# A change to a kernel

A Trainium2 kernel in Tile for eight cores. Each change is traced through the code before it is run; then its result is given, and at the end why.

## The inputs

From the reference program:

~~~python
kernel_name = 'mk_adaln_d1_jaxref_r8_479349'
_drawn_inputs = setup_float32
def setup_float32(seed: int=0):
    np.random.seed(seed)
    _w = jnp.asarray
    def _L0_attn_setup():
        import jax, jax.numpy as jnp
        import numpy as np
        B, S, H = (4, 256, 256)
        key = jax.random.key(0)
        k1, k2, k3 = jax.random.split(key, 3)
        xav_qkv = float(np.sqrt(6.0 / (H + 3 * H)))
        xav_out = float(np.sqrt(6.0 / (H + H)))
        return {'hidden_states': jax.random.normal(k1, (B, S, H), dtype=jnp.float32), 'w_qkv': jax.random.uniform(k2, (3 * H, H), minval=-xav_qkv, maxval=xav_qkv, dtype=jnp.float32), 'b_qkv': jnp.zeros((3 * H,), dtype=jnp.float32), 'w_out': jax.random.uniform(k3, (H, H), minval=-xav_out, maxval=xav_out, dtype=jnp.float32), 'b_out': jnp.zeros((H,), dtype=jnp.float32)}
    _L0_attn_in = _L0_attn_setup()
    def _L0_ffn_setup():
        import jax, jax.numpy as jnp
        import numpy as np
        GROUP_SIZE = 64
        def ternary_quant(w_fp32, g=GROUP_SIZE):
            w = w_fp32.astype(jnp.bfloat16)
            w_g = w.reshape(-1, g)
            scale = jnp.clip(jnp.mean(jnp.abs(w_g), axis=-1, keepdims=True), 1e-08, None)
            q = jnp.clip(jnp.round(w_g / scale), -1, 1)
            w_hat = (q * scale).reshape(w.shape)
            return w + jax.lax.stop_gradient(w_hat - w)
        def rms_norm(x):
            eps = jnp.finfo(x.dtype).eps.astype(jnp.float32)
            xf = x.astype(jnp.float32)
            inv = jax.lax.rsqrt(jnp.mean(xf * xf, axis=-1, keepdims=True) + eps)
            return (xf * inv).astype(x.dtype)
        key = jax.random.key(0)
        k1, k2, k3 = jax.random.split(key, 3)
        B, S, D = (2, 256, 256)
        H = 4 * D
        x = jax.random.normal(k1, (B, S, D), dtype=jnp.float32).astype(jnp.bfloat16)
        w_gate_up = jax.random.normal(k2, (2 * H, D), dtype=jnp.float32) * 0.02
        w_proj = jax.random.normal(k3, (D, H), dtype=jnp.float32) * 0.02
        return {'x': x, 'w_gate_up': w_gate_up, 'w_proj': w_proj}
    _L0_ffn_in = _L0_ffn_setup()
    _L0_c = _w((lambda *s: np.random.randn(*s).astype(np.float32) * 0.05)(2, 256))
    _L0_wmod = _w((lambda *s: np.random.randn(*s).astype(np.float32) * 0.05)(256, 6 * 256) * 256 ** (-0.5))
    _d = {'L0_attn_hidden_states': _L0_attn_in['hidden_states'], 'L0_attn_w_qkv': _L0_attn_in['w_qkv'], 'L0_attn_b_qkv': _L0_attn_in['b_qkv'], 'L0_attn_w_out': _L0_attn_in['w_out'], 'L0_attn_b_out': _L0_attn_in['b_out'], 'L0_ffn_w_gate_up': _L0_ffn_in['w_gate_up'], 'L0_ffn_w_proj': _L0_ffn_in['w_proj'], 'L0_c': _L0_c, 'L0_wmod': _L0_wmod}
    _x0 = _d['L0_attn_hidden_states']
    _d['L0_attn_hidden_states'] = jax.random.normal(jax.random.fold_in(jax.random.key(0), 1), (2, 512, 256), dtype=_x0.dtype)
    del _x0
    return _d
def setup_float32(seed=0):
    import zlib
    import numpy as np
    out = dict(_drawn_inputs(seed))
    spreads = {'L0_attn_b_qkv': (0.0, 0.333), 'L0_attn_b_out': (0.0, 0.338)}
    factors = {}
    for name, (base, spread) in spreads.items():
        noise = np.random.default_rng([zlib.crc32(name.encode()), seed]).standard_normal(out[name].shape)
        drawn = base * np.exp(spread * noise) if base else spread * noise
        out[name] = jnp.asarray(drawn.astype(out[name].dtype))
    for name, factor in factors.items():
        out[name] = (out[name] * factor).astype(out[name].dtype)
    return out
def setup_inputs():
    return {k: jnp.asarray(v).astype(jnp.bfloat16) for k, v in setup_float32(0).items()}
~~~

## The kernel

This version passes the check below.

~~~python
from contextlib import ExitStack
import concourse.bass as bass
from concourse import mybir
from concourse.libnrt import PhysicalAddress, get_dma_mask_from_physical, logical_to_physical_core_id
from concourse.masks import make_identity
BF = mybir.dt.bfloat16
F32 = mybir.dt.float32
I16 = mybir.dt.int16
ALU = mybir.AluOpType
AF = mybir.ActivationFunctionType
X = mybir.AxisListType.X
E = mybir.EngineType
def input_shard_spec():
    return {
        "L0_attn_hidden_states": ("core_a", None, None),
        "L0_c": ("core_a", None),
        "L0_ffn_w_gate_up": (("core_a", "core_b", "hbm"), None),
        "L0_ffn_w_proj": (None, ("core_a", "core_b", "hbm")),
    }
def kernel(tc, ins, outs):
    nc = tc.nc
    x, c = ins["L0_attn_hidden_states"], ins["L0_c"]
    wqkv, bqkv = ins["L0_attn_w_qkv"], ins["L0_attn_b_qkv"]
    wout, bout = ins["L0_attn_w_out"], ins["L0_attn_b_out"]
    wgu, wpj, wmod = ins["L0_ffn_w_gate_up"], ins["L0_ffn_w_proj"], ins["L0_wmod"]
    out = outs[0]
    T, V_, S_, G_, Y_ = nc.tensor, nc.vector, nc.scalar, nc.gpsimd, nc.sync
    with (
        tc.sbuf_pool(name="sb", bufs=1) as sb,
        tc.psum_pool(name="ps", bufs=1) as pp,
        ExitStack() as gather,
    ):
        def bank(b, dt=F32):
            return pp.tile([128, 512 if dt == F32 else 1024], dt, name="b%d" % b, tag="b%d" % b)
        def t(shape, dt, name):
            return sb.tile(shape, dt, name=name)
        x_all = t([128, 4, 256], BF, "x_all")
        wn = t([128, 768], BF, "wn")
        cT = t([128, 2], BF, "cT")
        wm = [t([128, 2, w], BF, "wm%d" % i) for i, w in enumerate((512, 256, 768))]
        wq = t([128, 6, 256], BF, "wq")
        wo = t([128, 2, 256], BF, "wo")
        brow = t([8, 128], BF, "brow")
        bq = t([128, 8], BF, "bq")
        ident = t([128, 128], BF, "ident")
        ones = t([128, 128], BF, "ones")
        epst = t([128, 2], F32, "epst")
        bones = t([128, 128], BF, "bones")
        c0011 = t([128, 6], F32, "c0011")
        dmy = t([128, 512], BF, "dmy")
        dps = [bank(7)]
        def warm(n, w=512):
            for _ in range(n):
                T.matmul(dps[0][:, 0:w], lhsT=dmy[:, 0:128], rhs=dmy[:, 0:w], start=True, stop=True)
        yn = t([128, 3, 256], BF, "yn")
        yf = t([128, 4, 256], BF, "yf")
        wmr = wmod[:, :].rearrange("(k p) n -> p k n", p=128)
        wqr = wqkv[:, :].rearrange("(j p) d -> p j d", p=128)
        xr = x[0, :, :].rearrange("(t p) d -> p t d", p=128)
        with tc.manual_schedule(engines={E.PE, E.DVE, E.Activation, E.Pool, E.SP}):
            Y_.dma_start(out=x_all[:, 0:2, :], in_=xr[:, 0:2, :])
            S_.dma_start(out=x_all[:, 2:4, :], in_=xr[:, 2:4, :])
            Y_.dma_start(out=cT[:], in_=c[0, :].rearrange("(k p) -> p k", p=128))
            S_.dma_start(out=wq[:, 0:4, :], in_=wqr[:, 0:4, :])
            Y_.dma_start(out=wm[0][:], in_=wmr[:, :, 0:512])
            Y_.dma_start(out=wm[1][:], in_=wmr[:, :, 512:768])
            Y_.dma_start(out=wn[:, 0:512].rearrange("p (a d) -> p a d", a=2), in_=wgu[:, :].rearrange("(a p) d -> p a d", p=128))
            Y_.dma_start(out=wo[:], in_=wout[:, :].rearrange("(j p) d -> p j d", p=128))
            Y_.dma_start(out=wq[:, 4:6, :], in_=wqr[:, 4:6, :])
            Y_.dma_start(out=wn[:, 512:768].rearrange("p (a d) -> p a d", a=2), in_=wpj[:, :].rearrange("(a p) d -> p a d", p=128))
            Y_.dma_start(out=wm[2][:], in_=wmr[:, :, 768:1536])
            S_.preload_act_table_set("natural_log_exp_and_others")
            V_.memset(dmy[:], 0.0)
            V_.memset(ones[:], 1.0)
            V_.memset(bones[:], 0.0)
            V_.memset(bones[0:64, 0:64], 1.0)
            V_.memset(bones[64:128, 64:128], 1.0)
            V_.memset(yn[:], 0.0)
            V_.memset(c0011[:], 0.0)
            V_.memset(c0011[:, 2:4], 1.0)
            make_identity(nc, ident[:])
            G_.dma_start(out=brow[0:6, :], in_=bqkv[:].rearrange("(k p) -> k p", p=128))
            G_.dma_start(out=brow[6:8, :], in_=bout[:].rearrange("(k p) -> k p", p=128))
            G_.memset(epst[:, 0:1], 1e-5)
            G_.memset(epst[:, 1:2], 1.1920928955078125e-07)
            G_.memset(yf[:], 0.0)
            pid_pe = T.partition_id()
            warm(5)
            st = t([128, 4, 6], F32, "st")
            mv = t([128, 2, 2], F32, "mv")
            mv23 = [t([128, 2], F32, "mv%d" % i) for i in (2, 3)]
            rs = [t([128, w], F32, "rs%d" % i) for i, w in enumerate((2, 1, 1))]
            rl = t([128, 2], F32, "rl")
            rl23 = [t([128, 1], F32, "rl%d" % i) for i in (2, 3)]
            n1 = t([128, 4, 256], BF, "n1")
            ce = t([128, 2], F32, "ce")
            sc = t([128, 2], BF, "sc")
            V_.bn_stats(st[:, 0, :], x_all[:, 0, :])
            V_.bn_stats(st[:, 1, :], x_all[:, 1, :])
            V_.bn_aggr(mv[:, 0, :], st[:, 0, :])
            V_.bn_aggr(mv[:, 1, :], st[:, 1, :])
            S_.activation(ce[:], cT[:], AF.Exp, scale=-1.0)
            S_.activation(ce[:], ce[:], AF.Ln, bias=1.0)
            S_.activation(rl[:, 0:2], mv[:, 0:2, 1], AF.Ln, bias=epst[:, 0:1])
            S_.activation(ce[:], ce[:], AF.Exp, scale=-1.0)
            S_.activation(rs[0][:], rl[:, 0:2], AF.Exp, scale=-0.5)
            G_.tensor_tensor(sc[:], ce[:], cT[:], ALU.mult)
            V_.bn_stats(st[:, 2, :], x_all[:, 2, :])
            V_.bn_stats(st[:, 3, :], x_all[:, 3, :])
            V_.bn_aggr(mv23[0][:], st[:, 2, :])
            V_.bn_aggr(mv23[1][:], st[:, 3, :])
            for i in range(2):
                S_.activation(rl23[i][:], mv23[i][:, 1:2], AF.Ln, bias=epst[:, 0:1])
            for i in range(2):
                S_.activation(rs[1 + i][:], rl23[i][:], AF.Exp, scale=-0.5)
            upb = bank(1, BF)
            T.transpose(upb[:, 0:8], brow[:, :], ident[0:8, 0:8])
            ap_ = bank(0)
            for m in range(2):
                for k in range(2):
                    T.matmul(ap_[:, m * 256:(m + 1) * 256], lhsT=wq[:, k, m * 128:(m + 1) * 128], rhs=wq[:, 2 + k, :], start=k == 0, stop=k == 1)
            As = t([128, 2, 256], BF, "As")
            S_.copy(As[:], ap_[:].rearrange("p (m d) -> p m d", m=2))
            tp, tpo = bank(2, BF), [bank(3, BF), bank(6, BF)]
            for i in range(4):
                if i == 2:
                    V_.tensor_copy(bq[:], upb[:, 0:8])
                V_.tensor_scalar(n1[:, i, :], x_all[:, i, :], mv[:, i, 0:1] if i < 2 else mv23[i - 2][:, 0:1], rs[0][:, i:i + 1] if i < 2 else rs[i - 1][:], ALU.subtract, ALU.mult)
            def ntr(i):
                for k in range(2):
                    T.transpose(tp[:, k * 512 + i * 128:k * 512 + (i + 1) * 128], n1[:, i, k * 128:(k + 1) * 128], ident[:])
            md = [t([128, 4], F32, "md0"), t([128, 6], F32, "md1")]
            gs = [t([128, 2], F32, "gs%d" % b) for b in range(2)]
            gm = [t([128, 2], F32, "gm%d" % b) for b in range(2)]
            gg = [t([128, 2], F32, "gg0"), t([128, 2], BF, "gg1")]
            ugs = t([128, 2], F32, "ugs")
            c16 = t([128, 2], F32, "c16")
            sab = t([128, 2], BF, "sab")
            def mod(dst, w, n):
                for j in range(n):
                    for k in range(2):
                        T.matmul(dst[:, j:j + 1], lhsT=w[:, k, j * 128:(j + 1) * 128], rhs=sc[:, k:k + 1], start=k == 0, stop=k == 1)
            def sh(b, k):
                return md[b][:, k:k + 1]
            def scl(b, k):
                return md[b][:, 2 + k:3 + k]
            def gate(b, raw):
                G_.tensor_scalar(gs[b][:], raw, 0.0, 0.5, ALU.is_ge, ALU.subtract)
                G_.tensor_tensor(gm[b][:], raw, gs[b][:], ALU.mult)
                G_.tensor_scalar(gm[b][:], gm[b][:], 0.125, 4.0, ALU.max, ALU.mult)
                G_.tensor_tensor(gg[b][:], gs[b][:], gm[b][:], ALU.mult)
            ntr(0)
            ntr(1)
            mp0 = bank(4)
            mod(mp0, wm[0], 4)
            for k in range(2):
                T.transpose(tpo[k][:, 0:128], n1[:].rearrange("p t d -> p (t d)")[:, bass.ds((pid_pe % 4) * 256 + k * 128, 128)], ident[:])
            up_ = bank(1)
            for m in range(2):
                for k in range(2):
                    T.matmul(up_[:, m:m + 1], lhsT=wq[:, 2 + k, m * 128:(m + 1) * 128], rhs=bq[:, k:k + 1], start=k == 0, stop=k == 1)
            ug = bank(5)
            mod(ug, wm[1], 2)
            ntr(2)
            ntr(3)
            hq = [t([128, 128], BF, "hq%d" % k) for k in range(2)]
            V_.tensor_tensor(md[0][:], mp0[:, 0:4], c0011[:, 0:4], ALU.add)
            V_.tensor_scalar(hq[0][:], tpo[0][:, 0:128], scl(0, 0), sh(0, 0), ALU.mult, ALU.add)
            S_.activation(hq[1][:], tpo[1][:, 0:128], AF.Identity, scale=scl(0, 1), bias=sh(0, 1))
            G_.tensor_copy(sab[:], md[0][:, 0:2])
            V_.tensor_copy(gg[0][:], ug[:, 0:2])
            V_.tensor_scalar(c16[:], md[0][:, 2:4], 0.0625, None, ALU.mult)
            V_.tensor_scalar(gs[0][:], gg[0][:], 0.0, 2.0, ALU.is_ge, ALU.mult)
            V_.scalar_tensor_tensor(gm[0][:], gg[0][:], -1.0, gg[0][:], ALU.mult, ALU.max)
            V_.tensor_copy(ugs[:], up_[:, 0:2])
            V_.tensor_scalar(gm[0][:], gm[0][:], 0.25, None, ALU.max)
            nT = [t([128, 512], BF, "nT%d" % k) for k in range(2)]
            for k in range(2):
                S_.copy(nT[k][:], tp[:, k * 512:(k + 1) * 512])
            qp = [bank(0), bank(5)]
            for m in range(2):
                for k in range(2):
                    T.matmul(qp[m][:, 0:128], lhsT=As[:, k, m * 128:(m + 1) * 128], rhs=hq[k][:], start=k == 0, stop=k == 1)
            qT = [t([128, 128], BF, "qT%d" % m) for m in range(2)]
            V_.scalar_tensor_tensor(gg[0][:], gs[0][:], -1.0, gm[0][:], ALU.add, ALU.mult)
            V_.tensor_scalar(qT[0][:], qp[0][:, 0:128], ugs[:, 0:1], c16[:, 0:1], ALU.add, ALU.mult)
            V_.tensor_scalar(qT[1][:], qp[1][:, 0:128], ugs[:, 1:2], c16[:, 1:2], ALU.add, ALU.mult)
            dga = [t([128, 128], BF, "dga%d" % k) for k in range(2)]
            for k in range(2):
                V_.tensor_scalar(dga[k][:], ident[:], gg[0][:, k:k + 1], None, ALU.mult)
            absw = [t([128, w], BF, "absw%d" % i) for i, w in enumerate((512, 256))]
            sgn = [t([128, w], BF, "sgn%d" % i) for i, w in enumerate((512, 256))]
            sT = [t([128, w], BF, "sT%d" % i) for i, w in enumerate((512, 256))]
            cmp = [t([128, 256], BF, "cmp%d" % i) for i in range(3)]
            wsh = [t([128, 256], BF, "wsh%d" % i) for i in range(3)]
            sS = [t([128, 256], BF, "sS%d" % i) for i in range(3)]
            hv = [slice(0, 256), slice(256, 512)]
            tqg = bank(6, BF)
            for a in range(2):
                for k in range(2):
                    T.transpose(tqg[:, a * 256 + k * 128:a * 256 + (k + 1) * 128], wn[:, a * 256 + k * 128:a * 256 + (k + 1) * 128], ident[:])
            S_.activation(absw[0][:], tqg[:, 0:512], AF.Abs)
            S_.activation(sgn[0][:], tqg[:, 0:512], AF.Sign)
            sp_ = bank(3)
            for k in range(2):
                T.matmul(sp_[:], lhsT=qT[k][:], rhs=nT[k][:], start=k == 0, stop=k == 1)
            wtp = bank(1)
            for j in range(2):
                for k in range(2):
                    T.matmul(wtp[:, k * 256 + j * 128:k * 256 + (j + 1) * 128], lhsT=wo[:, j, k * 128:(k + 1) * 128], rhs=dga[j][:], start=True, stop=True)
            ssg = bank(2)
            T.matmul(ssg[:], lhsT=bones[:], rhs=absw[0][:], start=True, stop=True)
            nm = t([128, 1], F32, "nm")
            V_.tensor_reduce(nm[:], sp_[:], X, ALU.max, negate=True)
            V_.tensor_scalar(sT[0][:], ssg[:], 1.0 / 64, 1e-8, ALU.mult, ALU.max)
            for a in range(2):
                V_.scalar_tensor_tensor(cmp[a][:], sT[0][:, hv[a]], 0.5, absw[0][:, hv[a]], ALU.mult, ALU.is_lt)
            G_.tensor_tensor(sS[0][:], sT[0][:, hv[0]], sgn[0][:, hv[0]], ALU.mult)
            woT = t([128, 2, 256], BF, "woT")
            S_.copy(woT[:], wtp[:].rearrange("p (k o) -> p k o", k=2))
            tq2 = bank(5, BF)
            for a in range(2):
                T.transpose(tq2[:, a * 128:(a + 1) * 128], wn[:, 512 + a * 128:512 + (a + 1) * 128], ident[:])
            mp1 = bank(7)
            mod(mp1, wm[2], 6)
            bb = bank(6)
            T.matmul(bb[:, 0:256], lhsT=ident[:], rhs=x_all[:].rearrange("p t d -> p (t d)")[:, bass.ds((pid_pe % 4) * 256, 256)], start=True, stop=False)
            for k in range(2):
                T.matmul(bb[:, k * 128:(k + 1) * 128], lhsT=bq[:, 6 + k:7 + k].broadcast_to([128, 128]), rhs=dga[k][:], start=False, stop=False)
            bp_ = bank(0)
            def bmm(m):
                for k in range(2):
                    T.matmul(bp_[:, m * 256:(m + 1) * 256], lhsT=wq[:, 4 + k, m * 128:(m + 1) * 128], rhs=woT[:, k, :], start=k == 0, stop=k == 1)
            Bs = t([128, 2, 256], BF, "Bs")
            P = [t([128, 256], BF, "P%d" % h) for h in range(2)]
            PT = [t([128, 256], BF, "PT%d" % h) for h in range(2)]
            ptp = [bank(1, BF), bank(4, BF)]
            def ptr(h):
                for i in range(2):
                    T.transpose(ptp[h][:, i * 128:(i + 1) * 128], P[h][:, i * 128:(i + 1) * 128], ident[:])
            for h in range(2):
                S_.activation(P[h][:], sp_[:, h * 256:(h + 1) * 256], AF.Exp, bias=nm[:])
            bmm(0)
            ptr(0)
            bmm(1)
            ptr(1)
            S_.copy(PT[0][:], ptp[0][:, 0:256])
            V_.tensor_copy(PT[1][:], ptp[1][:, 0:256])
            S_.copy(Bs[:], bp_[:].rearrange("p (m d) -> p m d", m=2))
            S_.activation(absw[1][:], tq2[:, 0:256], AF.Abs)
            V_.tensor_tensor(wsh[0][:], cmp[0][:], sS[0][:], ALU.mult)
            wallg = [t([128, 8, 256], BF, "wallg%d" % a) for a in range(2)]
            wallp = t([128, 8, 256], BF, "wallp")
            cc = gather.enter_context(tc.collective(replica_groups=[list(range(8))], shared_outs=[wallg[0][:], wallg[1][:], wallp[:]], sems=3))
            def spread(i, dst):
                return cc.remote_dma_broadcast_einops(dst[:], wsh[i][:], remote_sem=cc.sems[i], repeat="R p f -> S p R f")
            incs = [spread(0, wallg[0])]
            V_.tensor_tensor(sS[1][:], sT[0][:, hv[1]], sgn[0][:, hv[1]], ALU.mult)
            V_.tensor_tensor(md[1][:], mp1[:, 0:6], c0011[:], ALU.add)
            ct = [bank(2), bank(3)]
            def ctm(h, c_):
                for i in (2 * h, 2 * h + 1):
                    T.matmul(ct[c_][:, 0:128], lhsT=n1[:, i, c_ * 128:(c_ + 1) * 128], rhs=PT[h][:, (i % 2) * 128:(i % 2 + 1) * 128], start=i == 0, stop=i == 3)
            for k in range(2):
                T.matmul(bb[:, 0:256], lhsT=bq[:, 4 + k:5 + k].broadcast_to([128, 128]), rhs=woT[:, k, :], start=False, stop=False)
            ctm(0, 0)
            ctm(0, 1)
            ctm(1, 0)
            ctm(1, 1)
            ss2 = bank(1)
            T.matmul(ss2[:, 0:256], lhsT=bones[:], rhs=absw[1][:], start=True, stop=True)
            for k in range(2):
                T.matmul(bb[:, 0:256], lhsT=sab[:, k:k + 1].broadcast_to([128, 128]), rhs=Bs[:, k, :], start=False, stop=k == 1)
            cT_ = [t([128, 128], BF, "cT_%d" % k) for k in range(2)]
            V_.tensor_scalar(cT_[0][:], ct[0][:, 0:128], scl(0, 0), None, ALU.mult)
            S_.activation(cT_[1][:], ct[1][:, 0:128], AF.Copy, scale=scl(0, 1))
            V_.tensor_tensor(wsh[1][:], cmp[1][:], sS[1][:], ALU.mult)
            incs.append(spread(1, wallg[1]))
            gate(1, md[1][:, 4:6])
            op_ = bank(0)
            for k in range(2):
                T.matmul(op_[:, 0:256], lhsT=cT_[k][:], rhs=Bs[:, k, :], start=k == 0, stop=k == 1)
            rp = bank(4)
            for i in range(4):
                T.matmul(rp[:, 0:1], lhsT=PT[i // 2][:, (i % 2) * 128:(i % 2 + 1) * 128], rhs=ones[:, 0:1], start=i == 0, stop=i == 3)
            xb = t([128, 256], F32, "xb")
            S_.copy(xb[:], bb[:, 0:256])
            S_.activation(sgn[1][:], tq2[:, 0:256], AF.Sign)
            rsum = t([128, 1], F32, "rsum")
            V_.tensor_scalar(sT[1][:], ss2[:, 0:256], 1.0 / 64, 1e-8, ALU.mult, ALU.max)
            G_.tensor_tensor(sS[2][:], sT[1][:], sgn[1][:], ALU.mult)
            V_.reciprocal(rsum[:], rp[:, 0:1])
            x2 = t([128, 256], F32, "x2")
            V_.scalar_tensor_tensor(x2[:], op_[:, 0:256], rsum[:], xb[:], ALU.mult, ALU.add)
            st2 = t([128, 6], F32, "st2")
            mv2 = t([128, 2], F32, "mv2")
            rs2 = t([128, 1], F32, "rs2")
            S_.preload_act_table_set("abs_reciprocal_sqrt_and_small")
            gbp = bank(3)
            for k in range(2):
                T.matmul(gbp[:, k * 128:(k + 1) * 128], lhsT=gg[1][:, k:k + 1].broadcast_to([128, 128]), rhs=ident[:], start=True, stop=True)
            GB = t([128, 256], F32, "GB")
            V_.bn_stats(st2[:], x2[:])
            V_.bn_aggr(mv2[:], st2[:])
            S_.activation(rs2[:], mv2[:, 1:2], AF.Abs_reciprocal_sqrt, bias=epst[:, 0:1])
            S_.copy(GB[:], gbp[:, 0:256])
            S_.preload_act_table_set("silu_and_others")
            n2 = [t([128, 128], BF, "n2%d" % k) for k in range(2)]
            V_.scalar_tensor_tensor(cmp[2][:], sT[1][:], 0.5, absw[1][:], ALU.mult, ALU.is_lt)
            for k in range(2):
                V_.tensor_scalar(n2[k][:], x2[:, k * 128:(k + 1) * 128], mv2[:, 0:1], rs2[:], ALU.subtract, ALU.mult)
            V_.tensor_tensor(wsh[2][:], cmp[2][:], sS[2][:], ALU.mult)
            incs.append(spread(2, wallp))
            dps[0] = bank(7)
            warm(4)
            t2 = [bank(2, BF), bank(4, BF)]
            for k in range(2):
                T.transpose(t2[k][:, 0:128], n2[k][:], ident[:])
            h2T = [t([128, 128], BF, "h2T%d" % k) for k in range(2)]
            for k in range(2):
                V_.tensor_scalar(h2T[k][:], t2[k][:, 0:128], scl(1, k), sh(1, k), ALU.mult, ALU.add)
            for i, w in enumerate((*wallg, wallp)):
                cc.wait_inc(cc.sems[i], incs[i], acquire=[w[:]])
            gather.close()
            hid = [t([128, 2, 128], BF, "hid%d" % q) for q in range(4)]
            sg = [t([128, 2, 128], F32, "sg%d" % q) for q in range(4)]
            def gu(base, q, b):
                pt = bank(b)
                for i in range(2):
                    for k in range(2):
                        T.matmul(pt[:, i * 128:(i + 1) * 128], lhsT=wallg[q // 2][:, base + 2 * (q % 2) + i, k * 128:(k + 1) * 128], rhs=h2T[k][:], start=k == 0, stop=k == 1)
                return pt
            def pv(z):
                return z[:, 0:256].rearrange("p (j t) -> p j t", j=2)
            hsq = [t([128, 2, 128], BF, "hsq%d" % q) for q in range(4)]
            def mul(q, up):
                V_.tensor_tensor(hid[q][:], sg[q][:], pv(up), ALU.mult)
            def silu(q, gp):
                S_.activation(sg[q][:], pv(gp), AF.Silu)
            g0, u0 = gu(0, 0, 0), gu(4, 0, 1)
            silu(0, g0)
            mul(0, u0)
            g1, u1 = gu(0, 1, 3), gu(4, 1, 5)
            silu(1, g1)
            mul(1, u1)
            for q in (0, 1):
                G_.tensor_tensor(hsq[q][:], hid[q][:], hid[q][:], ALU.mult)
            g2, g3 = gu(0, 2, 6), gu(0, 3, 7)
            silu(2, g2)
            silu(3, g3)
            u2, u3 = gu(4, 2, 0), gu(4, 3, 1)
            V_.tensor_tensor(hid[2][:], sg[2][:], pv(u2), ALU.mult)
            V_.tensor_tensor(hid[3][:], sg[3][:], pv(u3), ALU.mult)
            for q in (2, 3):
                V_.tensor_tensor(hsq[q][:], hid[q][:], hid[q][:], ALU.mult)
            S_.preload_act_table_set("abs_reciprocal_sqrt_and_small")
            yy, ssp = bank(4), bank(2)
            def sumsq(q):
                for j in range(2):
                    T.matmul(ssp[:, 0:1], lhsT=hsq[q][:, j, :], rhs=ones[:, 0:1], start=q + j == 0, stop=q + j == 4)
            def ymm(q):
                for j in range(2):
                    T.matmul(yy[:, 0:256], lhsT=hid[q][:, j, :], rhs=wallp[:, 2 * (2 * (q % 2) + j) + q // 2, :], start=q + j == 0, stop=q + j == 4)
            ymm(0)
            ymm(1)
            ymm(2)
            sumsq(0)
            sumsq(1)
            ymm(3)
            sumsq(2)
            sumsq(3)
            rr = t([128, 1], F32, "rr")
            S_.activation(rr[:], ssp[:, 0:1], AF.Abs_reciprocal_sqrt, bias=epst[:, 1:2], scale=1.0 / 1024)
            yt = t([128, 256], F32, "yt")
            V_.tensor_tensor(yt[:], yy[:, 0:256], GB[:], ALU.mult)
            yo = t([128, 256], BF, "yo")
            V_.scalar_tensor_tensor(yo[:], yt[:], rr[:], x2[:], ALU.mult, ALU.add)
        outr = out[:, :, :].rearrange("b (r p) d -> b p r d", p=128)
        nc.sync.dma_start(out=outr[0][:, 0, :], in_=yo[:])
        with tc.collective(replica_groups=[list(range(8))], shared_outs=[yn[:], yf[:]], sems=2) as cc:
            sn, sf = cc.sems
            for arm in tc.SwitchCoreId([E.Pool], n=256):
                rank = arm.logical % 8
                phys = [logical_to_physical_core_id(arm.logical - rank + r, arm.node_id_4, trn_type="TRN2") for r in range(8)]
                masks = [get_dma_mask_from_physical(p, phys[0]) for p in phys]
                to = PhysicalAddress.from_phys(phys[0], node_id=arm.node_id_4)
                to = dict(pid=to.pnc, routing_id=to.rid, dma_engine_mask=masks[rank])
                if 0 < rank < 4:
                    cc.remote_dma(yn[:, rank - 1, :], yo[:], remote_sem=sn, **to)
                elif rank >= 4:
                    cc.remote_dma(yf[:, rank - 4, :], yo[:], remote_sem=sf, **to)
                if rank == 0:
                    cc.wait_entry_barrier(synchronizes=[yn[:], yf[:]])
                    cc.wait_inc(sn, sum(bin(m).count("1") for m in masks[1:4]), acquire=[yn[:]])
                    cc.wait_inc(sf, sum(bin(m).count("1") for m in masks[4:8]), acquire=[yf[:]])
        nc.sync.dma_start(out=outr[0][:, 1:4, :], in_=yn[:])
        nc.sync.dma_start(out=outr[1], in_=yf[:])
~~~

## The check

Each version is built for the chip and then run in the instruction-level simulator with its race detector on. The run must end, and the outputs must be finite and agree with the reference within bounds. A version can fail by a data race, a semaphore race, a deadlock, NaN or inf, wrong values, a read of memory that it has not written, or a refusal by the build. The simulator fills memory that was never written with NaN and refuses most reads of bytes that still belong to an earlier tile. Tile gives a tile its slot at its first write; tiles of one tag take their slots in the order in which the code first writes them, while other ready work may be reordered; a deadlock over slots is found when the kernel is built.

## Change 1, to the kernel above

~~~diff
--- before.py
+++ after.py
@@ -114,7 +114,6 @@
             for i in range(2):
                 S_.activation(rs[1 + i][:], rl23[i][:], AF.Exp, scale=-0.5)
             upb = bank(1, BF)
-            T.transpose(upb[:, 0:8], brow[:, :], ident[0:8, 0:8])
             ap_ = bank(0)
             for m in range(2):
                 for k in range(2):
@@ -123,12 +122,11 @@
             S_.copy(As[:], ap_[:].rearrange("p (m d) -> p m d", m=2))
             tp, tpo = bank(2, BF), [bank(3, BF), bank(6, BF)]
             for i in range(4):
-                if i == 2:
-                    V_.tensor_copy(bq[:], upb[:, 0:8])
                 V_.tensor_scalar(n1[:, i, :], x_all[:, i, :], mv[:, i, 0:1] if i < 2 else mv23[i - 2][:, 0:1], rs[0][:, i:i + 1] if i < 2 else rs[i - 1][:], ALU.subtract, ALU.mult)
             def ntr(i):
                 for k in range(2):
                     T.transpose(tp[:, k * 512 + i * 128:k * 512 + (i + 1) * 128], n1[:, i, k * 128:(k + 1) * 128], ident[:])
+            V_.tensor_copy(bq[:], upb[:, 0:8])
             md = [t([128, 4], F32, "md0"), t([128, 6], F32, "md1")]
             gs = [t([128, 2], F32, "gs%d" % b) for b in range(2)]
             gm = [t([128, 2], F32, "gm%d" % b) for b in range(2)]
@@ -149,20 +147,21 @@
                 G_.tensor_tensor(gm[b][:], raw, gs[b][:], ALU.mult)
                 G_.tensor_scalar(gm[b][:], gm[b][:], 0.125, 4.0, ALU.max, ALU.mult)
                 G_.tensor_tensor(gg[b][:], gs[b][:], gm[b][:], ALU.mult)
+            mp0 = bank(4)
+            T.transpose(upb[:, 0:8], brow[:, :], ident[0:8, 0:8])
+            mod(mp0, wm[0], 4)
             ntr(0)
             ntr(1)
-            mp0 = bank(4)
-            mod(mp0, wm[0], 4)
             for k in range(2):
                 T.transpose(tpo[k][:, 0:128], n1[:].rearrange("p t d -> p (t d)")[:, bass.ds((pid_pe % 4) * 256 + k * 128, 128)], ident[:])
+            ug = bank(5)
+            ntr(2)
+            ntr(3)
+            mod(ug, wm[1], 2)
             up_ = bank(1)
             for m in range(2):
                 for k in range(2):
                     T.matmul(up_[:, m:m + 1], lhsT=wq[:, 2 + k, m * 128:(m + 1) * 128], rhs=bq[:, k:k + 1], start=k == 0, stop=k == 1)
-            ug = bank(5)
-            mod(ug, wm[1], 2)
-            ntr(2)
-            ntr(3)
             hq = [t([128, 128], BF, "hq%d" % k) for k in range(2)]
             V_.tensor_tensor(md[0][:], mp0[:, 0:4], c0011[:, 0:4], ALU.add)
             V_.tensor_scalar(hq[0][:], tpo[0][:, 0:128], scl(0, 0), sh(0, 0), ALU.mult, ALU.add)
@@ -182,8 +181,8 @@
                 for k in range(2):
                     T.matmul(qp[m][:, 0:128], lhsT=As[:, k, m * 128:(m + 1) * 128], rhs=hq[k][:], start=k == 0, stop=k == 1)
             qT = [t([128, 128], BF, "qT%d" % m) for m in range(2)]
+            V_.tensor_scalar(qT[0][:], qp[0][:, 0:128], ugs[:, 0:1], c16[:, 0:1], ALU.add, ALU.mult)
             V_.scalar_tensor_tensor(gg[0][:], gs[0][:], -1.0, gm[0][:], ALU.add, ALU.mult)
-            V_.tensor_scalar(qT[0][:], qp[0][:, 0:128], ugs[:, 0:1], c16[:, 0:1], ALU.add, ALU.mult)
             V_.tensor_scalar(qT[1][:], qp[1][:, 0:128], ugs[:, 1:2], c16[:, 1:2], ALU.add, ALU.mult)
             dga = [t([128, 128], BF, "dga%d" % k) for k in range(2)]
             for k in range(2):
@@ -246,8 +245,8 @@
             ptr(1)
             S_.copy(PT[0][:], ptp[0][:, 0:256])
             V_.tensor_copy(PT[1][:], ptp[1][:, 0:256])
+            S_.activation(absw[1][:], tq2[:, 0:256], AF.Abs)
             S_.copy(Bs[:], bp_[:].rearrange("p (m d) -> p m d", m=2))
-            S_.activation(absw[1][:], tq2[:, 0:256], AF.Abs)
             V_.tensor_tensor(wsh[0][:], cmp[0][:], sS[0][:], ALU.mult)
             wallg = [t([128, 8, 256], BF, "wallg%d" % a) for a in range(2)]
             wallp = t([128, 8, 256], BF, "wallp")
@@ -269,27 +268,29 @@
             ctm(1, 1)
             ss2 = bank(1)
             T.matmul(ss2[:, 0:256], lhsT=bones[:], rhs=absw[1][:], start=True, stop=True)
+            rp = bank(4)
+            for i in range(4):
+                T.matmul(rp[:, 0:1], lhsT=PT[i // 2][:, (i % 2) * 128:(i % 2 + 1) * 128], rhs=ones[:, 0:1], start=i == 0, stop=i == 3)
             for k in range(2):
                 T.matmul(bb[:, 0:256], lhsT=sab[:, k:k + 1].broadcast_to([128, 128]), rhs=Bs[:, k, :], start=False, stop=k == 1)
             cT_ = [t([128, 128], BF, "cT_%d" % k) for k in range(2)]
             V_.tensor_scalar(cT_[0][:], ct[0][:, 0:128], scl(0, 0), None, ALU.mult)
             S_.activation(cT_[1][:], ct[1][:, 0:128], AF.Copy, scale=scl(0, 1))
+            rsum = t([128, 1], F32, "rsum")
+            S_.activation(sgn[1][:], tq2[:, 0:256], AF.Sign)
+            V_.reciprocal(rsum[:], rp[:, 0:1])
             V_.tensor_tensor(wsh[1][:], cmp[1][:], sS[1][:], ALU.mult)
             incs.append(spread(1, wallg[1]))
             gate(1, md[1][:, 4:6])
             op_ = bank(0)
             for k in range(2):
                 T.matmul(op_[:, 0:256], lhsT=cT_[k][:], rhs=Bs[:, k, :], start=k == 0, stop=k == 1)
-            rp = bank(4)
-            for i in range(4):
-                T.matmul(rp[:, 0:1], lhsT=PT[i // 2][:, (i % 2) * 128:(i % 2 + 1) * 128], rhs=ones[:, 0:1], start=i == 0, stop=i == 3)
+            dps[0] = bank(7)
+            warm(3)
             xb = t([128, 256], F32, "xb")
             S_.copy(xb[:], bb[:, 0:256])
-            S_.activation(sgn[1][:], tq2[:, 0:256], AF.Sign)
-            rsum = t([128, 1], F32, "rsum")
             V_.tensor_scalar(sT[1][:], ss2[:, 0:256], 1.0 / 64, 1e-8, ALU.mult, ALU.max)
             G_.tensor_tensor(sS[2][:], sT[1][:], sgn[1][:], ALU.mult)
-            V_.reciprocal(rsum[:], rp[:, 0:1])
             x2 = t([128, 256], F32, "x2")
             V_.scalar_tensor_tensor(x2[:], op_[:, 0:256], rsum[:], xb[:], ALU.mult, ALU.add)
             st2 = t([128, 6], F32, "st2")
@@ -311,8 +312,7 @@
                 V_.tensor_scalar(n2[k][:], x2[:, k * 128:(k + 1) * 128], mv2[:, 0:1], rs2[:], ALU.subtract, ALU.mult)
             V_.tensor_tensor(wsh[2][:], cmp[2][:], sS[2][:], ALU.mult)
             incs.append(spread(2, wallp))
-            dps[0] = bank(7)
-            warm(4)
+            warm(5)
             t2 = [bank(2, BF), bank(4, BF)]
             for k in range(2):
                 T.transpose(t2[k][:, 0:128], n2[k][:], ident[:])
~~~

### Trace

1. The hunks in order.
   - a: removes `T.transpose(upb[:, 0:8], brow[:, :], ident[0:8, 0:8])` from its place after `upb = bank(1, BF)` (tag b1).
   - b: takes `V_.tensor_copy(bq[:], upb[:, 0:8])` out of the `n1` loop (it ran at `i == 2`) and puts it after the definition of `ntr`.
   - c: puts the transpose into `upb` after `mp0 = bank(4)`; `mod(mp0, ...)` goes before `ntr(0)`; `ntr(2)`, `ntr(3)` and `mod(ug, ...)` go before the `up_` matmuls (b1).
   - d: swaps `qT[0]` and the last `gg[0]` on VectorE.
   - e: swaps `Bs` and `absw[1]` on ScalarE.
   - f: moves the `rp` group (b4), `rsum` and `sgn[1]` up; adds `dps[0] = bank(7)` and `warm(3)` after `op_`.
   - g: the later `dps[0] = bank(7)` goes and `warm(4)` becomes `warm(5)`.

2. Hunks a to c, code order around `upb`. The new text runs `upb = bank(1, BF)`, the four `ap_` matmuls, the `As` copy, the four `n1` operations, `def ntr`, then `V_.tensor_copy(bq[:], upb[:, 0:8])`. After that come the definitions of `mod`, `sh`, `scl` and `gate`, which issue nothing, then `mp0 = bank(4)`, and only then `T.transpose(upb[:, 0:8], ...)`. The read is therefore traced ahead of the write.

3. Does anything else write `upb[:, 0:8]` before that copy? The tile is made by `bank(1, BF)`; `bank` only calls `pp.tile`, which writes nothing. Up to the copy, PE writes `dps[0]` (bank 7, five warm matmuls) and `ap_` (bank 0). The `tp` and `tpo` tiles (banks 2, 3, 6) are created but not yet written. No earlier tile of tag b1 exists. So the 128 by 8 bf16 values have no producer when the copy is recorded.

4. Could the engines' independence rescue it, with VectorE simply arriving after PE? Dependencies come from the access history in the order the code is traced. A read followed by a write gives a write-after-read edge: the transpose waits for the copy, not the reverse. The copy has no PE wait for this data. Moreover `upb` takes its slot at its first write, and that write now follows the read, so the copy names a tile which has not yet been given any bytes. The first trip through this code meets it, on every core, since no branch encloses it.

5. What would the bytes hold? PSUM that was never written, which the simulator fills with NaN and whose written-bits it follows. `bq` would go on to the `up_` matmuls (`rhs=bq[:, k:k + 1]`), to `bb` through `bq[:, 6 + k:7 + k]`, and to `ugs`. NaN downstream would be a consequence, later than the read itself.

6. Rest of hunk c. `ug` (b5) is the first b5 tile, written by `mod(ug, wm[1], 2)` and read by `gg[0]` before `qp[1]` takes b5. `mp0` needs `sc`, which comes from GpSimd with no dependence on these transposes. `n1` is complete before `ntr` and the `tpo` transposes. Those orders hold.

7. Hunk d: does `qT[0]` need `gg[0]`? It reads `qp[0]`, `ugs`, `c16`; all are written earlier on VectorE or by PE, and `dga` still follows `gg[0]`. Closed. Hunk e: `absw[1]` reads `tq2` (b5), `Bs` reads `bp_` (b0); the two are independent, and both remain ahead of `ss2` and the `sab` matmuls.

8. Hunk f: `rp` takes b4 after `ptp[1]`, whose reader `V_.tensor_copy(PT[1][:], ...)` is earlier in the code; its four trips i = 0, 1, 2, 3 use `PT[0], PT[0], PT[1], PT[1]`, start at 0 and stop at 3. `V_.reciprocal` follows those matmuls. `sgn[1]` still reads `tq2` before `u1` claims b5.

9. Does `warm(3)` overwrite live `mp1` in b7? `md[1]` reads `mp1` earlier in the code, so the new b7 tile waits for that VectorE read. `warm(5)` then rewrites the same dummy tile on PE; the Trainium skill's PSUM page says matmuls start and complete in program order. `g3` takes b7 after both.

10. The moves in hunks d to g close. The one in a to c does not: `bq` is copied from `upb` ahead of the transpose that fills it, on every schedule. The expected first failure is a read of never-written PSUM, reported at that copy. NaN further on is the less likely first sign, and a slot cycle between the copy and the late first write is a smaller possibility.

Verdict before the run: it reads memory that it has not written, or goes out of bounds (chance of passing: 3 in 100).

### Result

The version read memory that it had not written, or went out of bounds.

~~~text
concourse.bass_interp.WorkerFailure: Worker process crashed during simulation: 1 (exit code 1), 2 (exit code 1), 3 (exit code 1), 4 (exit code 1), 5 (exit code 1), 6 (exit code 1), 7 (exit code 1), 8 (exit code 1)
Worker 1 raised RuntimeError: Attempt to read data for psum tensor b1_188 (id: 2) accessed memory that's uninitialized
(The other workers' errors are in this exception's `raised`, and on stderr.)
~~~

## Trying a fix

Steps 2 and 3 found it: `b1_188`, read uninitialized by worker 1, fits `upb`, tag b1, at `V_.tensor_copy(bq[:], upb[:, 0:8])`. The copy must follow the transpose in the code; placed right behind it, both keep the changed PE and VectorE orders.

~~~diff
--- before.py
+++ after.py
@@ -127,5 +127,4 @@
                 for k in range(2):
                     T.transpose(tp[:, k * 512 + i * 128:k * 512 + (i + 1) * 128], n1[:, i, k * 128:(k + 1) * 128], ident[:])
-            V_.tensor_copy(bq[:], upb[:, 0:8])
             md = [t([128, 4], F32, "md0"), t([128, 6], F32, "md1")]
             gs = [t([128, 2], F32, "gs%d" % b) for b in range(2)]
@@ -150,4 +149,5 @@
             mp0 = bank(4)
             T.transpose(upb[:, 0:8], brow[:, :], ident[0:8, 0:8])
+            V_.tensor_copy(bq[:], upb[:, 0:8])
             mod(mp0, wm[0], 4)
             ntr(0)
~~~

The copy now waits for the transpose, and `up_` takes b1 only after that copy. No VectorE instruction lies between the copy's old and new places, so its queue keeps its order, and no wait cycle appears. The b4, b5 and b7 tiles keep writers before readers. The tiles and the space they take are unchanged. The remaining risk is a fault in hunks d to g that the early crash hid; the trace finds none. Chance of passing: 94 in 100.

The patched version passed the check.

The pass confirms that the copy, placed behind its transpose, was the only repair that the check needed, and shows no second fault in the moves kept; no hunk was tested alone, and the patched version was not run on a chip. The patch cures the fault: it restores the read-after-write order and adds no other. It gives up no move within an engine's queue, and the printed code shows no other place to mend.

## Why change 1 failed

Tile derives dependencies from the access history in traced order, so the order of the code decides which of two accesses waits. Before the change the transpose preceded the `n1` loop, whose `i == 2` trip held the copy.

A chip would be harmed, by the Trainium skill's PSUM page: the bank keeps what the previous kernel left, or reads 0.0 in a fresh process, so wrong biases would feed `up_` and `bb`.

The trace in hindsight. Step 2 decided it, with step 3 ruling out another writer and step 4 a rescue by timing. Step 4 is false in "a tile which has not yet been given any bytes": the build finished and the simulator resolved the read to a named PSUM tensor, so bytes were assigned and merely uninitialized. The result also settles step 10's doubts: no slot cycle stopped the build, and the uninitialized read came before any reported NaN. Steps 6 to 9 cover moves that the patched version keeps, and it passes the check with them.

To carry over. When a change moves a producer or its reader, check that the write of the bytes that are read still comes before that read in code order, because Tile turns a read traced first into a write-after-read edge and does not make it wait for the later write.
